# A change to a kernel

A Trainium2 kernel in raw Bass. Each change is traced through the code before it is run; then its result is given, and at the end why.

## The inputs

From the reference program:

~~~python
kernel_name = 'mk_vit_tower_d1_tok_img256_r4_4801e3'
~~~

The reference program's inputs, by name, type and shape:

~~~text
x: float32 [4, 1, 224, 224]
L0_tok_pe_w: float32 [64, 1, 4, 4]
L0_tok_pe_b: float32 [64]
L0_tok_pe_ng: float32 [64]
L0_tok_pe_nb: float32 [64]
L0_tok_n1g: float32 [2, 64]
L0_tok_n1b: float32 [2, 64]
L0_tok_qkv_w: float32 [2, 192, 64]
L0_tok_qkv_b: float32 [2, 192]
L0_tok_rpb: float32 [2, 169, 8]
L0_tok_proj_w: float32 [2, 64, 64]
L0_tok_proj_b: float32 [2, 64]
L0_tok_n2g: float32 [2, 64]
L0_tok_n2b: float32 [2, 64]
L0_tok_w1: float32 [2, 256, 64]
L0_tok_b1: float32 [2, 256]
L0_tok_w2: float32 [2, 64, 256]
L0_tok_b2: float32 [2, 64]
L0_attn_ln1_g: float32 [64]
L0_attn_ln1_b: float32 [64]
L0_attn_qkv_w: float32 [64, 192]
L0_attn_qkv_b: float32 [192]
L0_attn_bias_table: float32 [1023]
L0_attn_scale: float32 []
L0_attn_proj_w: float32 [64, 64]
L0_attn_proj_b: float32 [64]
L0_attn_ln2_g: float32 [64]
L0_attn_ln2_b: float32 [64]
L0_ffn_gamma: float32 [64]
L0_ffn_beta: float32 [64]
L0_ffn_Wr: float32 [64, 8]
L0_ffn_br: float32 [8]
L0_ffn_W1: float32 [8, 64, 128]
L0_ffn_b1: float32 [8, 128]
L0_ffn_W2: float32 [8, 128, 64]
L0_ffn_b2: float32 [8, 64]
~~~

## The kernel

This version passes the check below. Parts that the changes do not touch are left out, as marked.

~~~python
import concourse.bass as bass
from concourse import mybir
from contextlib import ExitStack
F32 = mybir.dt.float32
BF16 = mybir.dt.bfloat16
U32 = mybir.dt.uint32
ALU = mybir.AluOpType
ACT = mybir.ActivationFunctionType
AX = mybir.AxisListType.X
B, HW, C = 4, 56, 64
PAIRS = B // 2
TP = 2 * HW
GW = 8
GROUPS = HW // GW
HALF = GW // 2 * TP
WS, NH, HD = 7, 8, 8
WN = WS * WS
NW = HW // WS
SHIFT = WS // 2
SCALE = HD ** -0.5
SLOT = 64
YW, YH = 66, 59
HP = NH // 2
N = HW * HW
KT = N // TP
QT = N // HALF
QFLAT = 4
KBIAS = 10
TAB = 1023
AK = 96
E, HID = 8, 128
# ... lines 32 to 40 stand in the diff
    "constants_loaded": "constants",
    "tables_loaded": "a stage's tables",
    "mlp_weights_loaded": "the MLP's weights",
    "stored": "the result is in DRAM",
}
SIGNALS = {
    "summed_vector": "VectorE: an even key tile's exponentials are added up",
    "summed_gpsimd": "GpSimd: an odd key tile's exponentials are added up",
    "row_free": "SyncE: the row of denominators is in DRAM",
    "query_set": "VectorE: the next query tile is in the products' buffer",
    "attn_evacuated": "ScalarE: a query tile's outputs and denominators are in SBUF",
    "attn_exponentials": "ScalarE: a key tile's exponentials are in SBUF",
    "attn_scored": "TensorE: a key tile's scores less the maxima",
# ... lines 54 to 69 left out
    "gain_applied": "GpSimd: a group times its gain",
    "gate_scored": "TensorE: a group's router logits",
    "gate_step": "VectorE: a step of the gating",
    "gelu_done": "ScalarE: half of the hidden activations of a half group",
    "hidden_ready": "TensorE: half of the hidden layer of a half group",
    "keys_by_head": "GpSimd: a chunk's keys, block-diagonal by head",
    "keys_evacuated": "the keys have left PSUM",
    "keys_ready": "TensorE: a tile of keys",
    "keys_rounded": "ScalarE: a key tile's high part, and the tile itself",
    "lead_ready": "VectorE: the first logit less the second",
    "maxima_ready": "VectorE: maxima of rows of scores",
    "maximum_moved": "TensorE: the maxima as a row",
# ... lines 82 to 88 stand in the diff
    "output_ready": "GpSimd: a group of the attention's output with gain and bias",
    "outputs_evacuated": "ScalarE: a chunk's outputs are in SBUF",
    "outputs_normalised": "VectorE: outputs over their denominators",
    "outputs_ready": "TensorE: a chunk's outputs",
    "outputs_staged": "GpSimd: a group's outputs are in the projection's buffer",
    "patchT_ready": "VectorE: transposed patches are in SBUF",
    "patches_ready": "VectorE: a group's pixels by patch",
    "patches_transposed": "TensorE: a group's patches, transposed",
    "probs_evacuated": "ScalarE: transposed exponentials are in SBUF",
    "probs_transposed": "TensorE: exponentials, transposed",
    "projected": "TensorE: a group's projection",
    "projection_biased": "VectorE: a group's projection with its bias",
# ... lines 101 to 129 left out
def build(nc, img, out, d):
    d["dens"] = nc.dram_tensor("dens", (B * N,), F32).ap()
    ctx = ExitStack()
    with ctx:
        def sb(name, shape, dt=F32):
            return ctx.enter_context(nc.sbuf_tensor(name, shape, dt))
# ... lines 136 to 138 left out
            def at(self, n):
                return n + self.past
        on = {name: Signal(name) for name in (*LOADS, *SIGNALS)}
        def ended(**counts):
            for name, n in counts.items():
                on[name].past += n
        with nc.Block() as block:
            @block.sync
            def _(e):
                for name in SIGNALS:
                    e.nop(nofuse=True).then_inc(on[name].sem, 1)
        xr = sb("xr", [TP, PAIRS * HW + GW, C])
        ident = sb("ident", [128, 128])
        cols = sb("cols_sb", [128, len(COLS)])
        rows = sb("rows_sb", [TP, len(ROWS), C])
        neghalf = sb("neghalf", [TP, GW])
        cent = sb("cent", [TP, 2, GW, C])
        sq = sb("sq", [TP, GW, C])
        stat = sb("stat", [TP, 5, GW])
        bank = [ctx.enter_context(nc.psum_tensor(f"bank{i}", [128, 512], F32)) for i in range(8)]
        def col(name, p0=0, p1=C):
            return cols[p0:p1, COLS.index(name):COLS.index(name) + 1]
        def row(name, n=GW):
            return rows[:, ROWS.index(name), :].unsqueeze(1).broadcast_to([TP, n, C])
        def group(p, w):
            return xr[:, bass.ds(p * HW + w, GW), :]
        def per_token(ap):
            return ap.unsqueeze(2).broadcast_to([TP, GW, C])
        def norm_vector(e, x, k, n, freed=None, weight=1.0, extra=EPS, copy_out=None):
            e.tensor_reduce(out=stat[:, 0, :], in_=x, axis=AX, op=ALU.add).then_inc(on["summed"].sem, 1)
            e.wait_ge(on["summed"].sem, on["summed"].at(n + 1))
            e.tensor_scalar(stat[:, 1, :], stat[:, 0, :], 1.0 / C, None, ALU.mult).then_inc(on["mean_ready"].sem, 1)
            e.wait_ge(on["mean_ready"].sem, on["mean_ready"].at(n + 1))
            if freed:
                e.wait_ge(freed[0].sem, freed[0].at(freed[1]))
            e.tensor_tensor(cent[:, k], x, per_token(stat[:, 1, :]), ALU.subtract).then_inc(on["centred"].sem, 1)
            e.wait_ge(on["squared"].sem, on["squared"].at(n + 1))
            e.tensor_reduce(out=stat[:, 2, :], in_=sq[:], axis=AX, op=ALU.add).then_inc(on["squares_summed"].sem, 1)
            e.wait_ge(on["squares_summed"].sem, on["squares_summed"].at(n + 1))
            e.tensor_scalar(stat[:, 3, :], stat[:, 2, :], weight / C, extra, ALU.mult, ALU.add).then_inc(on["variance_ready"].sem, 1)
            e.wait_ge(on["rstd_ready"].sem, on["rstd_ready"].at(n + 1))
            e.tensor_tensor(cent[:, k], cent[:, k], per_token(stat[:, 4, :]), ALU.mult).then_inc(on["normalised"].sem, 1)
# ... lines 181 to 186 stand in the diff
        def norm_ended(n):
            ended(summed=n, mean_ready=n, centred=n, squared=n, squares_summed=n, variance_ready=n,
                  rstd_ready=n, normalised=n)
        def transpose_group(e, k, n):
            e.wait_ge(on["normalised"].sem, on["normalised"].at(n + 1))
            e.wait_ge(on["evacuated"].sem, on["evacuated"].at(2 * n))
            e.nop(nofuse=True)
            for half in range(2):
                for w in range(4):
                    last = e.transpose(bank[half][0:C, w * TP:(w + 1) * TP], cent[:, k, half * 4 + w, :],
                                       ident[0:TP, 0:TP])
                last.then_inc(on["transposed"].sem, 1)
# ... lines 199 to 209 left out
        with ExitStack() as part:
# ... lines 211 to 215 left out
            with nc.Block() as block:
                @block.sync
                def _(e):
# ... lines 219 to 223 left out
                    for to, src in loads:
                        e.dma_start(to, src).then_inc(on["constants_loaded"].sem, 16)
                @block.gpsimd
                def _(e):
                    e.memset(neghalf[:], -0.5).then_inc(on["cleared"].sem, 1)
                    e.memset(px[:, :, :, 4 * HW:], 0.0).then_inc(on["cleared"].sem, 1)
                    e.memset(xr[:, PAIRS * HW:, :], 0.0).then_inc(on["cleared"].sem, 1)
                    e.wait_ge(on["cleared"].sem, on["cleared"].at(3))
                    def body(n, p, w, p1, w1):
                        norm_gpsimd(e, n)
                        e.wait_ge(on["normalised"].sem, on["normalised"].at(n + 1))
                        e.tensor_tensor(gained[:], cent[:, p], row("peg"), ALU.mult).then_inc(on["gain_applied"].sem, 1)
                        e.wait_ge(on["gain_applied"].sem, on["gain_applied"].at(n + 1))
                        e.tensor_tensor(group(p, w), gained[:], row("pen"), ALU.add).then_inc(on["embedded"].sem, 1)
                        e.wait_ge(on["embedded"].sem, on["embedded"].at(n + 1))
                    loop_groups(e, body)
                @block.vector
                def _(e):
                    e.wait_ge(on["image_loaded"].sem, on["image_loaded"].at(16 * 5))
                    e.wait_ge(on["constants_loaded"].sem, on["constants_loaded"].at(16 * len(loads)))
                    e.wait_ge(on["cleared"].sem, on["cleared"].at(3))
                    for l in range(BLOCKS):
                        e.tensor_scalar(qbias[:, l:l + 1], col(f"qb{l}"), SCALE, None, ALU.mult).then_inc(on["qbias_ready"].sem, 1)
                    def take_patches(n, p, w):
# ... lines 248 to 251 left out
                        e.tensor_copy(patchT[:, p], bank[2 + p][:, 0:TP]).then_inc(on["patchT_ready"].sem, 1)
                    take_patches(0, 0, 0)
                    def body(n, p, w, p1, w1):
                        take_patches(n + 1, p1, w1)
                        e.wait_ge(on["convolved"].sem, on["convolved"].at(n + 1))
                        e.tensor_tensor(group(p, w), bank[4 + p][0:TP, :].rearrange("q (w c) -> q w c", c=C),
                                             row("peb"), ALU.add).then_inc(on["conv_biased"].sem, 1)
                        e.wait_ge(on["conv_biased"].sem, on["conv_biased"].at(n + 1))
                        e.nop(nofuse=True)
                        norm_vector(e, group(p, w), p, n, freed=(on["embedded"], n))
# ... lines 262 to 266 left out
                def _(e):
                    def convolve(n, p):
                        e.wait_ge(on["patches_ready"].sem, on["patches_ready"].at(n + 1))
                        e.wait_ge(on["patchT_ready"].sem, on["patchT_ready"].at(n))
                        e.transpose(bank[2 + p][:, 0:TP], patches[:].rearrange("q w i -> q (w i)"),
                                         ident[0:TP, 0:TP]).then_inc(on["patches_transposed"].sem, 1)
                        e.wait_ge(on["patchT_ready"].sem, on["patchT_ready"].at(n + 1))
                        e.matmul(bank[4 + p][0:TP, :], patchT[:, p], pew[:], start=True, stop=True).then_inc(on["convolved"].sem, 1)
                    convolve(0, 0)
                    def body(n, p, w, p1, w1):
                        e.wait_ge(on["conv_biased"].sem, on["conv_biased"].at(n))
                        convolve(n + 1, p1)
                    loop_groups(e, body)
            G = PAIRS * GROUPS
# ... lines 281 to 284 left out
        def swin_block(l):
            shift = SHIFT * l
            with ExitStack() as part:
                def psb(name, shape, dt=F32):
                    return part.enter_context(nc.sbuf_tensor(f"{name}_{l}", shape, dt))
# ... lines 290 to 303 left out
                with nc.Block() as block:
                    @block.sync
                    def _(e):
                        for to, src in ((sel[:], d["sel"]), (heads[:], d["heads"]), (vmask[:], d["vmask"]),
                                        (rpb[C:C + WN], d["rpb"][:, l]), (masks[C:C + WN], d["masks"])):
                            e.dma_start(to, src).then_inc(on["tables_loaded"].sem, 16)
                        for k in range(2):
                            for s in range(NW):
                                e.dma_start(qwin[C:C + WN, k, s, 0:WN], d["ident"][0:WN, 0:WN]).then_inc(on["tables_loaded"].sem, 16)
# ... lines 313 to 317 left out
                            e.memset(a, 0.0).then_inc(on["cleared"].sem, 1)
                            e.wait_ge(on["cleared"].sem, on["cleared"].at(i + 1))
# ... lines 320 to 327 left out
                        def body(n, p, w, p1, w1):
                            e.nop(nofuse=True)
                            norm_vector(e, group(p1, w1), p1, n + 1, freed=(on["transposed"], 2 * n))
# ... lines 331 to 336 left out
                        e.wait_ge(on["cleared"].sem, on["cleared"].at(6))
                        norm_scalar(e, 0, 0)
                        def body(n, p, w, p1, w1):
                            norm_scalar(e, p1, n + 1)
                            for half in range(2):
                                e.wait_ge(on["transposed"].sem, on["transposed"].at(2 * n + half + 1))
                                e.nop(nofuse=True)
                                e.activation(yo[0:C, 2 * p:2 * p + 2, bass.ds(w + 4 * half, 4), 0:HW]
                                                  .rearrange("c b w h -> c w b h"),
                                                  bank[half][0:C, 0:HALF].rearrange("c (w b h) -> c w b h", w=4, b=2),
                                                  ACT.Identity, scale=col(f"n1g{l}"), bias=col(f"n1b{l}")).then_inc(on["evacuated"].sem, 1)
# ... lines 348 to 350 left out
                def bias_rows(e, w_edge):
                    for k in range(2):
                        for s in range(NW):
                            to = kbd[C:C + WN, k, s]
# ... lines 355 to 374 left out
                def windows(w_from, w_to):
# ... lines 376 to 386 left out
                    QK, V, S, T, O, D = bank[0], bank[1], (bank[2], bank[3]), (bank[4], bank[5]), bank[6], bank[7]
                    with nc.Block() as block:
# ... lines 389 to 400 left out
                        def _(e):
# ... lines 402 to 430 left out
                                    e.wait_ge(on["outputs_evacuated"].sem, on["outputs_evacuated"].at(n))
# ... lines 432 to 438 left out
                                    last.then_inc(on["outputs_ready"].sem, 1)
                            def main(n, b, w, k, ahead):
# ... lines 441 to 455 left out
                                e.wait_ge(on["outputs_evacuated"].sem, on["outputs_evacuated"].at(n + 1))
# ... lines 457 to 460 left out
                        def _(e):
                            e.nop(nofuse=True).then_inc(on["probs_evacuated"].sem, 2)
                            def head(n, b, w, k):
                                e.wait_ge(on["qk_ready"].sem, on["qk_ready"].at(n + 1))
                                e.activation(qwin[0:C, k].rearrange("c s t -> c (s t)"), QK[0:C, :], ACT.Identity,
                                                  scale=SCALE, bias=qbias[:, l:l + 1]).then_inc(on["queries_evacuated"].sem, 1)
                                e.wait_ge(on["keys_by_head"].sem, on["keys_by_head"].at(n))
                                e.activation(ksb[:].rearrange("c s t -> c (s t)"), QK[C:128, :], ACT.Identity,
                                                  bias=col(f"kb{l}")).then_inc(on["keys_evacuated"].sem, 1)
# ... lines 470 to 472 left out
                            def evacuate(n, g):
                                e.wait_ge(on["probs_transposed"].sem, on["probs_transposed"].at(4 * n + g + 2))
                                e.copy(pT[:, g % 2], T[g % 2][:, :]).then_inc(on["probs_evacuated"].sem, 1)
                            def main(n, b, w, k, ahead):
# ... lines 477 to 485 left out
                                e.wait_ge(on["outputs_ready"].sem, on["outputs_ready"].at(n + 1))
                                e.wait_ge(on["outputs_normalised"].sem, on["outputs_normalised"].at(n))
                                e.copy(osb[:], O[:, :]).then_inc(on["outputs_evacuated"].sem, 1)
                            loop_chunks(e, head, main)
                        @block.vector
                        def _(e):
                            e.nop(nofuse=True).then_inc(on["shifted"].sem, 2)
                            def head(n, b, w, k):
                                e.wait_ge(on["values_ready"].sem, on["values_ready"].at(n + 1))
                                e.tensor_tensor(vbd[:, k, :, :, 0:16].rearrange("t s h c -> t (s h) c"),
                                                     V[:, :].rearrange("t (x c) -> t x c", c=16),
                                                     vmask[:].unsqueeze(1).broadcast_to([128, NW * HP, 16]), ALU.mult).then_inc(on["values_by_head"].sem, 1)
# ... lines 498 to 505 left out
                            def main(n, b, w, k, ahead):
# ... lines 507 to 513 left out
                                e.tensor_tensor(tokens(b, w), slots(osb[:].rearrange("c (s t) -> c s t", s=NW)),
                                                     slots(rden[:].rearrange("c (s t) -> c s t", s=NW)), ALU.mult).then_inc(on["outputs_normalised"].sem, 1)
# ... lines 516 to 539 left out
                with nc.Block() as block:
                    @block.gpsimd
                    def _(e):
                        def body(n, p, w, p1, w1):
                            e.wait_ge(on["projected"].sem, on["projected"].at(n))
                            e.nop(nofuse=True)
                            e.tensor_copy(ost[:, p].rearrange("c w (b h) -> c w b h", b=2),
                                               yo[:, 2 * p:2 * p + 2, bass.ds(w, GW), 0:HW].rearrange("c b w h -> c w b h")).then_inc(on["outputs_staged"].sem, 1)
                        loop_groups(e, body)
                    @block.tensor
                    def _(e):
                        def body(n, p, w, p1, w1):
                            e.wait_ge(on["outputs_staged"].sem, on["outputs_staged"].at(n + 1))
                            e.wait_ge(on["residual_added"].sem, on["residual_added"].at(n))
                            for x in range(GW):
                                last = e.matmul(bank[p][0:TP, C * x:C * (x + 1)], ost[:, p, x], pw[:, l], start=True, stop=True)
                            last.then_inc(on["projected"].sem, 1)
                        loop_groups(e, body)
                    @block.vector
                    def _(e):
                        def body(n, p, w, p1, w1):
                            e.wait_ge(on["projected"].sem, on["projected"].at(n + 1))
                            e.tensor_tensor(group(p, w), group(p, w), bank[p][0:TP, :].rearrange("t (w c) -> t w c", c=C),
                                                 ALU.add).then_inc(on["residual_added"].sem, 1)
                        loop_groups(e, body)
                G = 2 * GROUPS
                ended(outputs_staged=G, projected=G, residual_added=G)
# ... lines 567 to 575 stand in the diff
                        e.dma_start(w1[:], d["w1"][:, l]).then_inc(on["mlp_weights_loaded"].sem, 16)
                        e.dma_start(w2[:], d["w2"][:, l]).then_inc(on["mlp_weights_loaded"].sem, 16)
# ... lines 578 to 621 stand in the diff
                                for f in range(2):
# ... lines 623 to 641 stand in the diff
            def psb(name, shape, dt=F32):
                return part.enter_context(nc.sbuf_tensor(name, shape, dt))
            hT = psb("hT", [128, B, N])
            tok = psb("tok", [C + 1, N])
            kst = psb("kst", [AK, N])
            khi, klo = psb("khi", [128, N], BF16), psb("klo", [128, N], BF16)
            vst = psb("vst", [TP, KT, C])
            qst = psb("qst", [AK, HALF])
            qnext = psb("qnext", [C + 1, HALF])
            ones = psb("ones", [TP, 1])
# ... lines 652 to 664 left out
            with nc.Block() as block:
                @block.sync
                def _(e):
# ... lines 668 to 671 left out
                    for to, src in ((biasT, d["ext"]), (biasQ, d["extq"])):
                        e.dma_start(to[:], bass.AP(src.tensor, 0, [[1, TP], [1, to.shape[1]]])).then_inc(on["tables_loaded"].sem, 16)
# ... lines 674 to 676 left out
                def _(e):
                    for i, (a, v) in enumerate(((kst[C:AK], 0.0), (kst[C:C + 1], 1.0), (qst[C:AK], 0.0),
                                                (ones[:], 1.0), (tok[C:C + 1], 1.0))):
                        e.memset(a, v).then_inc(on["cleared"].sem, 1)
                        e.wait_ge(on["cleared"].sem, on["cleared"].at(i + 1))
# ... lines 682 to 687 left out
                        e.tensor_scalar(t[:, at], bank[2 + i % 2][0:TP, 0:at.stop - at.start], col("last", 0, TP), None,
                                             ALU.subtract).then_inc(on["bias_set"].sem, 1)
                    norm_vector(e, group(0, 0), 0, 0, weight=1 + EPS, extra=EPS ** 2)
                    def body(n, p, w, p1, w1):
                        e.nop(nofuse=True)
                        norm_vector(e, group(p1, w1), p1, n + 1, freed=(on["transposed"], 2 * n), weight=1 + EPS, extra=EPS ** 2)
# ... lines 694 to 696 left out
                def _(e):
                    e.wait_ge(on["tables_loaded"].sem, on["tables_loaded"].at(16 * 9))
                    for i, (t, at) in enumerate(pieces):
                        e.wait_ge(on["bias_set"].sem, on["bias_set"].at(max(i - 1, 0)))
                        e.matmul(bank[2 + i % 2][0:TP, 0:at.stop - at.start], flip[:], t[:, at], start=True, stop=True).then_inc(on["bias_flipped"].sem, 1)
                    loop_groups(e, lambda n, p, w, p1, w1: transpose_group(e, p, n))
                @block.scalar
                def _(e):
                    norm_scalar(e, 0, 0)
                    def body(n, p, w, p1, w1):
                        norm_scalar(e, p1, n + 1)
                        for half in range(2):
                            e.wait_ge(on["transposed"].sem, on["transposed"].at(2 * n + half + 1))
                            e.nop(nofuse=True)
                            e.activation(hT[0:C, 2 * p:2 * p + 2, :].rearrange("c b (h w) -> c w b h", w=HW)
                                              [:, bass.ds(w + 4 * half, 4)],
                                              bank[half][0:C, 0:HALF].rearrange("c (w b h) -> c w b h", w=4, b=2),
                                              ACT.Identity, scale=col("ag"), bias=col("ab")).then_inc(on["evacuated"].sem, 1)
# ... lines 715 to 717 left out
            S, M, X, O = bank[0:4], bank[4:6], bank[6], bank[7]
# ... lines 719 to 738 left out
            with nc.Block() as block:
                @block.sync
                def _(e):
                    with e.Fori(0, B) as b:
                        with e.Fori(0, QT) as q:
# ... lines 744 to 748 left out
                            e.nop(nofuse=True).then_inc(on["row_free"].sem, 1)
                @block.gpsimd
                def _(e):
                    e.nop(nofuse=True).then_inc(on["summed_gpsimd"].sem, 2)
                    def image(b):
                        pass
                    def tile(b, q, Q, U, first, late, then):
                        e.wait_ge(on["denominators_ready"].sem, on["denominators_ready"].at(Q))
                        for t in range(1, KT, 2):
# ... lines 758 to 761 left out
                            else:
                                e.wait_ge(on["summed_gpsimd"].sem, on["summed_gpsimd"].at(KT // 2 * Q + t // 2 + 2))
                                e.tensor_tensor(psum[:, 1], psum[:, 1], pexp[:, t % 4], ALU.add).then_inc(on["summed_gpsimd"].sem, 1)
# ... lines 765 to 911 left out
                def _(e):
# ... lines 913 to 951 left out
                    def tile(b, q, Q, U, first, late, then):
                        def bias(q, U, late, t):
# ... lines 954 to 1001 left out
            with nc.Block() as block:
# ... lines 1003 to 1010 left out
                def _(e):
# ... lines 1012 to 1016 left out
                    def body(n, p, w, p1, w1):
                        stage(n, p, w)
                        norm_gpsimd(e, n)
                        e.wait_ge(on["normalised"].sem, on["normalised"].at(n + 1))
                        e.tensor_tensor(gained[:], cent[:, p], row("a2g"), ALU.mult).then_inc(on["gain_applied"].sem, 1)
                        e.wait_ge(on["gain_applied"].sem, on["gain_applied"].at(n + 1))
                        e.tensor_tensor(raw[:, p], gained[:], row("a2b"), ALU.add).then_inc(on["output_ready"].sem, 1)
                        e.wait_ge(on["output_ready"].sem, on["output_ready"].at(n + 1))
                        e.nop(nofuse=True)
                        e.tensor_tensor(group(p, w), group(p, w), raw[:, p], ALU.add).then_inc(on["residual_added"].sem, 1)
# ... lines 1027 to 1029 left out
                    def body(n, p, w, p1, w1):
                        e.wait_ge(on["outputs_staged"].sem, on["outputs_staged"].at(n + 1))
                        e.wait_ge(on["outputs_normalised"].sem, on["outputs_normalised"].at(n))
                        for x in range(GW):
                            last = e.matmul(bank[p][0:TP, C * x:C * (x + 1)], ost[:, p, x], awp[:], start=True, stop=True)
                        last.then_inc(on["projected"].sem, 1)
# ... lines 1036 to 1040 left out
                def _(e):
# ... lines 1042 to 1044 left out
                    e.tensor_scalar(rden[:, 0:PAIRS * HW], rden[:, 0:PAIRS * HW], col("scale", 0, TP), None, ALU.mult
                                    ).then_inc(on["weights_scaled"].sem, 1)
                    e.wait_ge(on["weights_scaled"].sem, on["weights_scaled"].at(2))
                    def body(n, p, w, p1, w1):
                        e.wait_ge(on["projected"].sem, on["projected"].at(n + 1))
                        e.nop(nofuse=True)
                        e.tensor_tensor(raw[:, p], bank[p][0:TP, :].rearrange("t (w c) -> t w c", c=C),
                                        per_token(rden[:, bass.ds(p * HW + w, GW)]), ALU.mult
                                        ).then_inc(on["outputs_normalised"].sem, 1)
                        e.wait_ge(on["outputs_normalised"].sem, on["outputs_normalised"].at(n + 1))
                        e.tensor_tensor(raw[:, p], raw[:, p], row("apb"), ALU.add).then_inc(on["projection_biased"].sem, 1)
                        e.wait_ge(on["projection_biased"].sem, on["projection_biased"].at(n + 1))
                        norm_vector(e, raw[:, p], p, n, freed=(on["residual_added"], n))
                    loop_groups(e, body)
            G = 2 * GROUPS
# ... lines 1060 to 1062 left out
        with ExitStack() as part:
            def psb(name, shape, dt=F32):
                return part.enter_context(nc.sbuf_tensor(name, shape, dt))
# ... lines 1066 to 1068 left out
            hid = psb("ehid", [HID, 2, E, HALF])
            lg, top = psb("lg", [TP, GW, E]), psb("top", [TP, GW, E])
            at = psb("at", [TP, GW, E], U32)
# ... lines 1072 to 1074 left out
            one = psb("one", [TP, 2, GW, E])
            gate = psb("gate", [TP, 2, GW, E])
            ysb = psb("ysb", [128, 2, E // 2, HALF])
# ... lines 1078 to 1081 left out
            with nc.Block() as block:
                @block.sync
                def _(e):
                    for to, src in ((wr, d["wr"]), (ew1, d["ew1"]), (ew2, d["ew2"]),
                                    (eb2, d["eb2"]),
                                    (number, d["number"].unsqueeze(0).broadcast_to([TP, E]))):
                        e.dma_start(to[:], src).then_inc(on["tables_loaded"].sem, 16)
                    e.wait_ge(on["tables_loaded"].sem, on["tables_loaded"].at(16 * 5))
                @block.gpsimd
                def _(e):
                    e.memset(xn[C:AK], 0.0).then_inc(on["ones_set"].sem, 1)
# ... lines 1093 to 1105 stand in the diff
                        e.tensor_tensor(group(p, w), group(p, w), mix[:, p], ALU.add).then_inc(on["residual_added"].sem, 1)
                    loop_groups(e, body)
                @block.vector
                def _(e):
                    norm_vector(e, group(0, 0), 0, 0, weight=1 + EPS, extra=EPS ** 2)
                    e.wait_ge(on["tables_loaded"].sem, on["tables_loaded"].at(16 * 5))
                    e.nop(nofuse=True).then_inc(on["expert_weighted"].sem, 2)
                    def body(n, p, w, p1, w1):
                        step = STEPS * n
                        e.wait_ge(on["gate_scored"].sem, on["gate_scored"].at(n + 1))
                        e.tensor_copy(lg[:].rearrange("t w e -> t (w e)"), bank[2][0:TP, 0:GW * E]).then_inc(on["gate_step"].sem, 1)
# ... lines 1117 to 1142 left out
                        e.tensor_tensor(gate[:, p], one[:, 0], one[:, 1], ALU.add).then_inc(on["gate_step"].sem, 1)
# ... lines 1144 to 1146 left out
                        def weight(x):
                            e.wait_ge(on["experts_done"].sem, on["experts_done"].at(GW * n + x + 1))
                            e.wait_ge(on["mixed"].sem, on["mixed"].at(GW * n + max(x - 1, 0)))
                            e.tensor_tensor(yw[:, x % 2].rearrange("t (e c) -> t e c", e=E),
                                                 bank[6 + x % 2][0:TP, :].rearrange("t (e c) -> t e c", e=E),
                                                 gate[:, p, x].unsqueeze(2).broadcast_to([TP, E, C]), ALU.mult).then_inc(on["expert_weighted"].sem, 1)
                        weight(0)
                        e.wait_ge(on["residual_added"].sem, on["residual_added"].at(n))
                        for x in range(GW):
# ... lines 1156 to 1158 left out
                            e.tensor_reduce(out=mix[:, p, x], in_=yw[:, x % 2].rearrange("t (e c) -> t c e", e=E), axis=AX,
                                                 op=ALU.add).then_inc(on["mixed"].sem, 1)
                    loop_groups(e, body)
                @block.scalar
                def _(e):
                    e.nop(nofuse=True).then_inc(on["expert_gelu"].sem, 2)
                    def evacuate_tokens(n):
                        for half in range(2):
                            e.wait_ge(on["transposed"].sem, on["transposed"].at(2 * n + half + 1))
                            e.activation(xn[0:C, 4 * half:4 * half + 4].rearrange("c w t -> c (w t)"), bank[half][0:C, 0:HALF],
                                              ACT.Identity, scale=col("fg"), bias=col("fb")).then_inc(on["evacuated"].sem, 1)
                    def evacuate_outputs(n, k):
                        e.wait_ge(on["outputs_ready"].sem, on["outputs_ready"].at(E * n + k + 1))
                        e.activation(ysb[:, k // 4, k % 4], bank[5][:, 0:HALF], ACT.Identity, bias=eb2[:, k % 4:k % 4 + 1]
                                     ).then_inc(on["outputs_evacuated"].sem, 1)
                    evacuate_tokens(0)
                    def body(n, p, w, p1, w1):
                        for i in range(2 * E):
                            e.wait_ge(on["expert_hidden"].sem, on["expert_hidden"].at(2 * E * n + i + 1))
                            e.activation(hid[:, i // E, i % E], bank[3 + i % 2][:, 0:HALF], ACT.Gelu,
                                              bias=col(f"eb{i % E}", 0, 128)).then_inc(on["expert_gelu"].sem, 1)
                            if i >= 3 and i % 2:
                                evacuate_outputs(n, (i - 3) // 2)
                            if i == TANH_AT:
                                e.wait_ge(on["lead_ready"].sem, on["lead_ready"].at(n + 1))
                                e.activation(tanh[:], lead[:], ACT.Tanh, scale=0.5).then_inc(on["tanh_ready"].sem, 1)
                        evacuate_tokens(n + 1)
                        evacuate_outputs(n, E - 1)
                    loop_groups(e, body)
                @block.tensor
                def _(e):
                    e.wait_ge(on["tables_loaded"].sem, on["tables_loaded"].at(16 * 5))
                    e.wait_ge(on["ones_set"].sem, on["ones_set"].at(2))
                    def hidden(n, i):
                        half, x = divmod(i, E)
                        e.wait_ge(on["expert_gelu"].sem, on["expert_gelu"].at(2 * E * n + i + 1))
                        e.matmul(bank[3 + i % 2][:, 0:HALF], ew1[:, x], xn[:, 4 * half:4 * half + 4].rearrange("c w t -> c (w t)"),
                                 start=True, stop=True).then_inc(on["expert_hidden"].sem, 1)
                    def outputs(n, k):
                        half, j = divmod(k, E // 2)
                        e.wait_ge(on["expert_gelu"].sem, on["expert_gelu"].at(2 * E * n + 2 * k + 4))
                        e.wait_ge(on["outputs_evacuated"].sem, on["outputs_evacuated"].at(E * n + k))
# ... lines 1201 to 1203 left out
                        last.then_inc(on["outputs_ready"].sem, 1)
                    def by_token(n, x):
                        e.wait_ge(on["outputs_evacuated"].sem, on["outputs_evacuated"].at(E * n + (4 if x < 4 else 8)))
# ... lines 1207 to 1212 left out
                    def body(n, p, w, p1, w1):
                        e.wait_ge(on["evacuated"].sem, on["evacuated"].at(2 * n + 2))
# ... lines 1215 to 1229 left out
            G = 2 * GROUPS
# ... lines 1231 to 1240 left out
def layouts(i):
    import numpy as np
    t = {k: np.asarray(v) for k, v in i.items()}
    T = lambda k: t["L0_tok_" + k]
    A = lambda k: t["L0_attn_" + k]
    FF = lambda k: t["L0_ffn_" + k]
    f = np.float32
    vec = {"ag": A("ln1_g"), "ab": A("ln1_b"),
           "fg": FF("gamma"), "fb": FF("beta"),
           "scale": np.broadcast_to(A("scale").reshape(1), (128,)),
           "last": np.broadcast_to(A("bias_table")[-1:], (128,))}
# ... lines 1252 to 1257 stand in the diff
        vec[f"eb{q}"] = FF("b1")[q]
# ... lines 1259 to 1265 stand in the diff
    wv = np.concatenate([T("qkv_w")[:, 2 * C:].transpose(2, 0, 1), T("qkv_b")[:, 2 * C:][None]], 0)
    pw = np.zeros((HP, 32, BLOCKS, C), f)
    pw[:, 0:16] = T("proj_w").transpose(2, 0, 1).reshape(HP, 16, BLOCKS, C)
    pw[0, 16] = T("proj_b")
    c, r = np.divmod(np.arange(WN), WS)
    rel = (r[:, None] - r[None, :] + WS - 1) * (2 * WS - 1) + c[:, None] - c[None, :] + WS - 1
    edge = lambda x: (x >= WS - SHIFT).astype(int)
    masks = np.stack([np.where(g[:, None] != g[None, :], f(-100), f(0))
                      for g in (edge(r), edge(c), 2 * edge(r) + edge(c))], 1)
    sel = np.zeros((128, 128), f)
    for q in range(128):
        hp, j = divmod(q, 32)
        sel[32 * hp + (17 if 8 <= j < 16 or j == 17 else 16), q] = 1
    heads = np.zeros((C, NH), f)
    vmask = np.zeros((128, 16), f)
    for h in range(NH):
        heads[HD * h:HD * (h + 1), h] = 1
    vmask[0:64, 0:8] = 1
    vmask[64:128, 8:16] = 1
    table = A("bias_table")
    ext = table[TAB - 1 - np.clip(np.arange(2352 + TP) - 1440, 0, TAB - 1)]
# ... lines 1287 to 1293 stand in the diff
         "wr": np.concatenate([FF("Wr"), FF("br")[None], np.zeros((AK - C - 1, E), f)], 0),
         "ew1": np.concatenate([FF("W1").transpose(1, 0, 2), np.zeros((AK - C, E, HID), f)], 0),
         "ew2": FF("W2").transpose(1, 0, 2), "eb2": FF("b2").reshape(E // 2, 128).T,
         "ext": ext, "flip": np.eye(TP, dtype=f)[::-1], "bias2": np.stack([A("qkv_b")[C:2 * C], A("qkv_b")[0:C]], 1), "extq": extq, "number": np.arange(E, dtype=f)}
    return x
def kernel(**inputs):
    import numpy as np
    import concourse.bacc as bacc
    from concourse.bass_utils import run_bass_kernel_spmd as run
    nc = bacc.Bacc("TRN2", target_bir_lowering=False, num_devices=1)
    arrays = {f"in_{k}": np.ascontiguousarray(v) for k, v in layouts(inputs).items()}
    arrays["in_x"] = np.ascontiguousarray(inputs["x"])
# ... lines 1306 to 1309 left out
~~~

## The check

Each version is built for the chip and then run in the instruction-level simulator with its race detector on. The run must end, and the outputs must be finite and agree with the reference within bounds. A version can fail by a data race, a semaphore race, a deadlock, NaN or inf, wrong values, a read of memory that it has not written, or a refusal by the build. The simulator fills memory that was never written with NaN and refuses most reads of bytes that still belong to an earlier tile.

## Change 1, to the kernel above

~~~diff
--- before.py
+++ after.py
@@ -32,9 +32,9 @@
 EPS = 1e-5
 BLOCKS = 2
 COLS = (["n1g0", "n1b0", "n1g1", "n1b1", "n2g0", "n2b0", "n2g1", "n2b1", "qb0", "kb0", "qb1", "kb1",
-         "ag", "ab", "fg", "fb", "scale", "last"]
+         "ag", "ab", "fg", "fb", "scale", "last", "b20", "b21"]
         + [f"mb{l}{f}" for l in range(2) for f in range(2)] + [f"eb{e}" for e in range(E)])
-ROWS = ["peb", "peg", "pen", "b20", "b21", "apb", "a2g", "a2b"]
+ROWS = ["peb", "peg", "pen", "apb", "a2g", "a2b"]
 LOADS = {
     "denominators_stored": "a query tile's denominators are in DRAM",
     "image_loaded": "pixels and the embedding's weights",
@@ -82,7 +82,6 @@
     "maximum_set": "ScalarE: that row is below the queries",
     "mean_ready": "VectorE: a group's means",
     "mixed": "VectorE: a column's sum over experts",
-    "mlp_biased": "GpSimd: the second layer's bias is added to the residual stream",
     "mlp_ready": "TensorE: a group's MLP output",
     "normalised": "VectorE: a group's normalised tokens",
     "ones_set": "GpSimd: rows and columns of ones",
@@ -181,6 +180,9 @@
         def norm_scalar(e, k, n):
             e.wait_ge(on["centred"].sem, on["centred"].at(n + 1))
             e.activation(sq[:], cent[:, k], ACT.Square).then_inc(on["squared"].sem, 1)
+        def norm_squares(e, k, n):
+            e.wait_ge(on["centred"].sem, on["centred"].at(n + 1))
+            e.tensor_tensor(sq[:], cent[:, k], cent[:, k], ALU.mult).then_inc(on["squared"].sem, 1)
         def norm_gpsimd(e, n):
             e.wait_ge(on["variance_ready"].sem, on["variance_ready"].at(n + 1))
             e.tensor_tensor(stat[:, 4, :], stat[:, 3, :], neghalf[:], ALU.pow).then_inc(on["rstd_ready"].sem, 1)
@@ -567,9 +569,10 @@
             with ExitStack() as part:
                 def psb(name, shape, dt=F32):
                     return part.enter_context(nc.sbuf_tensor(f"{name}_{l}", shape, dt))
-                y = psb("mlp_in", [C, GW, TP])
+                y = psb("mlp_in", [AK, GW, TP])
                 hid = psb("mlp_hid", [128, 2, GW, TP])
-                w1, w2 = psb("w1", [C, 2 * HID]), psb("w2", [128, 2, C])
+                ysb = psb("mlp_out", [128, HALF])
+                w1, w2 = psb("w1", [AK, 2 * HID]), psb("w2", [128, 2, C])
                 with nc.Block() as block:
                     @block.sync
                     def _(e):
@@ -578,44 +581,54 @@
                         e.wait_ge(on["mlp_weights_loaded"].sem, on["mlp_weights_loaded"].at(32))
                     @block.gpsimd
                     def _(e):
+                        e.memset(y[C:AK], 0.0).then_inc(on["cleared"].sem, 1)
+                        e.wait_ge(on["cleared"].sem, on["cleared"].at(1))
+                        norm_squares(e, 0, 0)
                         norm_gpsimd(e, 0)
+                        norm_squares(e, 1, 1)
+                        norm_gpsimd(e, 1)
                         def body(n, p, w, p1, w1_):
-                            norm_gpsimd(e, n + 1)
-                            e.wait_ge(on["centred"].sem, on["centred"].at(n + 1))
-                            e.nop(nofuse=True)
-                            e.tensor_tensor(group(p, w), group(p, w), row(f"b2{l}"), ALU.add).then_inc(on["mlp_biased"].sem, 1)
+                            norm_squares(e, p, n + 2)
+                            norm_gpsimd(e, n + 2)
                         loop_groups(e, body)
                     @block.vector
                     def _(e):
                         norm_vector(e, group(0, 0), 0, 0)
+                        norm_vector(e, group(1, 0), 1, 1)
                         def body(n, p, w, p1, w1_):
                             e.nop(nofuse=True)
-                            norm_vector(e, group(p1, w1_), p1, n + 1, freed=(on["transposed"], 2 * n))
-                            e.wait_ge(on["mlp_biased"].sem, on["mlp_biased"].at(n + 1))
+                            norm_vector(e, group(p, w + GW), p, n + 2, freed=(on["transposed"], 2 * n + 2))
                             e.wait_ge(on["mlp_ready"].sem, on["mlp_ready"].at(n + 1))
-                            e.tensor_tensor(group(p, w), group(p, w), bank[6][0:TP, :].rearrange("t (w c) -> t w c", c=C),
-                                                 ALU.add).then_inc(on["residual_added"].sem, 1)
+                            e.nop(nofuse=True)
+                            halves = group(p, w).rearrange("t (h w) c -> t h w c", h=2)
+                            e.tensor_tensor(halves, halves, bank[7][0:TP, :].rearrange("t (w h c) -> t h w c", h=2, c=C),
+                                            ALU.add).then_inc(on["residual_added"].sem, 1)
                         loop_groups(e, body)
                     @block.scalar
                     def _(e):
-                        norm_scalar(e, 0, 0)
-                        def body(n, p, w, p1, w1_):
-                            norm_scalar(e, p1, n + 1)
+                        def evacuate_tokens(n):
                             for half in range(2):
                                 e.wait_ge(on["transposed"].sem, on["transposed"].at(2 * n + half + 1))
-                                e.activation(y[:, 4 * half:4 * half + 4].rearrange("c w t -> c (w t)"), bank[half][0:C, 0:HALF],
+                                e.activation(y[0:C, 4 * half:4 * half + 4].rearrange("c w t -> c (w t)"), bank[half][0:C, 0:HALF],
                                                   ACT.Identity, scale=col(f"n2g{l}"), bias=col(f"n2b{l}")).then_inc(on["evacuated"].sem, 1)
+                        def gelus(n):
                             for half in range(2):
                                 for f in range(2):
                                     e.wait_ge(on["hidden_ready"].sem, on["hidden_ready"].at(4 * n + 2 * half + f + 1))
                                     e.activation(hid[:, f, 4 * half:4 * half + 4].rearrange("c w t -> c (w t)"),
                                                       bank[2 + 2 * half + f][:, 0:HALF], ACT.Gelu, bias=col(f"mb{l}{f}", 0, 128)).then_inc(on["gelu_done"].sem, 1)
+                        evacuate_tokens(0)
+                        gelus(0)
+                        def body(n, p, w, p1, w1_):
+                            evacuate_tokens(n + 1)
+                            e.wait_ge(on["outputs_ready"].sem, on["outputs_ready"].at(n + 1))
+                            e.activation(ysb[:], bank[6][:, 0:HALF], ACT.Identity, bias=col(f"b2{l}", 0, 128)
+                                         ).then_inc(on["outputs_evacuated"].sem, 1)
+                            gelus(n + 1)
                         loop_groups(e, body)
                     @block.tensor
                     def _(e):
-                        e.wait_ge(on["mlp_weights_loaded"].sem, on["mlp_weights_loaded"].at(32))
-                        def body(n, p, w, p1, w1_):
-                            transpose_group(e, p, n)
+                        def hidden(n):
                             e.wait_ge(on["gelu_done"].sem, on["gelu_done"].at(4 * n))
                             for half in range(2):
                                 e.wait_ge(on["evacuated"].sem, on["evacuated"].at(2 * n + half + 1))
@@ -623,19 +636,31 @@
                                     e.matmul(bank[2 + 2 * half + f][:, 0:HALF], w1[:, HID * f:HID * (f + 1)],
                                                   y[:, 4 * half:4 * half + 4].rearrange("c w t -> c (w t)"),
                                                   start=True, stop=True).then_inc(on["hidden_ready"].sem, 1)
+                        e.wait_ge(on["mlp_weights_loaded"].sem, on["mlp_weights_loaded"].at(32))
+                        e.wait_ge(on["cleared"].sem, on["cleared"].at(1))
+                        transpose_group(e, 0, 0)
+                        hidden(0)
+                        def body(n, p, w, p1, w1_):
+                            transpose_group(e, p1, n + 1)
+                            e.wait_ge(on["gelu_done"].sem, on["gelu_done"].at(4 * n + 4))
+                            e.wait_ge(on["outputs_evacuated"].sem, on["outputs_evacuated"].at(n))
+                            for f in range(2):
+                                for half in range(2):
+                                    last = e.matmul(bank[6][C * half:C * (half + 1), 0:HALF], w2[:, f],
+                                                    hid[:, f, 4 * half:4 * half + 4].rearrange("c w t -> c (w t)"),
+                                                    start=f == 0, stop=f == 1)
+                            last.then_inc(on["outputs_ready"].sem, 1)
+                            hidden(n + 1)
+                            e.wait_ge(on["outputs_evacuated"].sem, on["outputs_evacuated"].at(n + 1))
                             e.wait_ge(on["residual_added"].sem, on["residual_added"].at(n))
-                            for x in range(GW):
-                                if x % 4 == 0:
-                                    e.wait_ge(on["gelu_done"].sem, on["gelu_done"].at(4 * n + (2 if x == 0 else 4)))
-                                for f in range(2):
-                                    last = e.matmul(bank[6][0:TP, C * x:C * (x + 1)], hid[:, f, x], w2[:, f],
-                                                    start=f == 0, stop=f == 1)
+                            for x in range(4):
+                                last = e.transpose(bank[7][0:TP, 128 * x:128 * (x + 1)], ysb[:, TP * x:TP * (x + 1)], ident[:])
                             last.then_inc(on["mlp_ready"].sem, 1)
                         loop_groups(e, body)
                 G = 2 * GROUPS
-                norm_ended(G + 1)
-                ended(mlp_weights_loaded=32, mlp_biased=G, mlp_ready=G, residual_added=G, transposed=2 * G, evacuated=2 * G,
-                      hidden_ready=4 * G, gelu_done=4 * G)
+                norm_ended(G + 2)
+                ended(mlp_weights_loaded=32, mlp_ready=G, residual_added=G, transposed=2 * G + 2, evacuated=2 * G + 2,
+                      hidden_ready=4 * G + 4, gelu_done=4 * G + 4, outputs_ready=G, outputs_evacuated=G, cleared=1)
         swin_block(0)
         swin_block(1)
         with ExitStack() as part:
@@ -1093,13 +1118,10 @@
                     e.wait_ge(on["ones_set"].sem, on["ones_set"].at(1))
                     e.memset(xn[C:C + 1], 1.0).then_inc(on["ones_set"].sem, 1)
                     e.wait_ge(on["ones_set"].sem, on["ones_set"].at(2))
-                    def squares(n, k):
-                        e.wait_ge(on["centred"].sem, on["centred"].at(n + 1))
-                        e.tensor_tensor(sq[:], cent[:, k], cent[:, k], ALU.mult).then_inc(on["squared"].sem, 1)
-                    squares(0, 0)
+                    norm_squares(e, 0, 0)
                     norm_gpsimd(e, 0)
                     def body(n, p, w, p1, w1):
-                        squares(n + 1, p1)
+                        norm_squares(e, p1, n + 1)
                         norm_gpsimd(e, n + 1)
                         e.wait_ge(on["mixed"].sem, on["mixed"].at(GW * (n + 1)))
                         e.nop(nofuse=True)
@@ -1252,6 +1274,7 @@
     for l in range(BLOCKS):
         vec |= {f"n1g{l}": T("n1g")[l], f"n1b{l}": T("n1b")[l], f"n2g{l}": T("n2g")[l], f"n2b{l}": T("n2b")[l],
                 f"qb{l}": T("qkv_b")[l, 0:C], f"kb{l}": T("qkv_b")[l, C:2 * C]}
+        vec[f"b2{l}"] = np.concatenate([T("b2")[l]] * 2, 0)
         for q in range(2):
             vec[f"mb{l}{q}"] = T("b1")[l, 128 * q:128 * (q + 1)]
     for q in range(E):
@@ -1259,7 +1282,7 @@
     cols = np.zeros((128, len(COLS)), f)
     for n, k in enumerate(COLS):
         cols[:len(vec[k]), n] = vec[k]
-    rows = np.stack([T("pe_b"), T("pe_ng"), T("pe_nb"), T("b2")[0], T("b2")[1], A("proj_b"), A("ln2_g"), A("ln2_b")])
+    rows = np.stack([T("pe_b"), T("pe_ng"), T("pe_nb"), A("proj_b"), A("ln2_g"), A("ln2_b")])
     pew = np.zeros((GW, 16, GW, C), f)
     for w in range(GW):
         pew[w, :, w, :] = T("pe_w").reshape(C, 16).T
@@ -1287,7 +1310,7 @@
     extq = table[np.clip(np.arange(2576 + TP), 0, TAB - 1)]
     x = {"cols": cols, "rows": rows, "ident": np.eye(128, dtype=f), "pew": pew.reshape(128, GW * C),
          "wqk": T("qkv_w")[:, 0:2 * C].transpose(2, 0, 1), "wv": wv, "pw": pw.reshape(128, BLOCKS, C),
-         "w1": T("w1").transpose(2, 0, 1), "w2": T("w2").transpose(2, 0, 1).reshape(2, 128, BLOCKS, C).transpose(1, 2, 0, 3),
+         "w1": np.concatenate([T("w1").transpose(2, 0, 1), np.zeros((AK - C, BLOCKS, 2 * HID), f)], 0), "w2": T("w2").transpose(2, 0, 1).reshape(2, 128, BLOCKS, C).transpose(1, 2, 0, 3),
          "awq": A("qkv_w")[:, 0:C], "awk": A("qkv_w")[:, C:2 * C],
          "awv": np.concatenate([A("qkv_w")[:, 2 * C:], A("qkv_b")[2 * C:][None]], 0), "awp": np.concatenate([A("proj_w")] * 2, 0),
          "rpb": T("rpb")[:, rel].transpose(1, 0, 3, 2), "masks": masks, "sel": sel, "heads": heads, "vmask": vmask,
~~~

### Trace

1. Hunks in order.
- `COLS` gains `b20`, `b21`; `ROWS` loses them; `mlp_biased` leaves `SIGNALS`.
- `norm_squares` is defined: it writes `sq` and increments `squared`.
- MLP buffers: `y` and `w1` go from 64 to 96 partitions; `ysb` [128, 448] is new.
- MLP GpSimd: a memset of `y[C:AK]`, then squares and powers two groups ahead.
- MLP VectorE: norms two groups ahead; the residual is read from bank 7 through `halves`.
- MLP ScalarE: evacuation and GELU run one group ahead; `ysb` is filled from bank 6.
- MLP TensorE: `hidden` is split out, outputs go to bank 6 in two partition halves, and transposes go to bank 7.
- `ended` counts change; the FFN uses `norm_squares`; `layouts` changes `vec`, `rows` and `w1`.

2. Tables. `col(...)` looks its name up with `COLS.index`, and the array is filled by `for n, k in enumerate(COLS)`, so inserted names stay consistent. `vec["b2l"]` is `T("b2")[l]` twice, 128 values, read as `col(f"b2{l}", 0, 128)`. `rows` stacks six arrays in the order of the six names in `ROWS`. No printed line still uses `row("b20")` or `mlp_biased`.

3. Are partitions 64 to 95 of `y` and `w1` defined? `e.memset(y[C:AK], 0.0)` covers 32 partitions from 64. TensorE waits on `cleared` at 1 before `hidden(0)`. `w1` is loaded from an array padded with `AK - C` zero rows, and TensorE waits for 32 on `mlp_weights_loaded`. ScalarE only writes `y[0:C]`. The contraction over 96 rows therefore adds zeros.

4. Group indices. G is 14, with n = 0 to 13 and p alternating. VectorE normalises group(0,0), then group(1,0), then in body n `group(p, w + GW)`, which is group n+2. At n = 12 this starts at 48+8 = 56, the first row of pair 1: a dummy value from written memory. At n = 13 it starts at 56+48+8 = 112 and ends at 120. `xr` has PAIRS*HW + GW = 120 rows, and the embedding block did `e.memset(xr[:, PAIRS * HW:, :], 0.0)`. A zero variance gets EPS, so the power stays finite. The read at n = 12 of data added at n = 1 is ordered: TensorE waits on `residual_added` before a later `mlp_ready`, which VectorE waits for.

5. Is `cent[:, p]` overwritten too early? Norm n+2 waits for `transposed` at 2n+2, the second half of group n. For n = 0 that is 2, given by the prologue `transpose_group(e, 0, 0)`; for n = 13 it is 28, given in body 12 by `transpose_group(e, p1, 13)`. GpSimd's read of `cent` precedes `squared`, which VectorE waits for before normalising in place.

6. `sq` and `stat`. GpSimd squares group m after `centred` at m+1, having already waited for `variance_ready` at m, which comes after the reduction of the old `sq`. VectorE rewrites `stat[:, 3]` only after `squared` of the new group, which GpSimd issues after the earlier power; does that order the two? The power of m signals `rstd_ready`, and VectorE waited for it in norm m. `stat[:, 4]` is rewritten after `variance_ready` m+1, while its reader, normalise m, sits earlier on VectorE's queue. The Trainium skill's VectorE page says the next operation, if held, does not start until the pipe has emptied, and its PSUM page says the engine's queue is strict FIFO; the VectorE page's warning concerns a read after an unwaited write. Here the hazard is a write by another engine, made after several later VectorE instructions, waited for on the way, have signalled completion. Closed.

7. ScalarE against TensorE on `y` and `hid`. Body n begins `evacuate_tokens(n + 1)`, overwriting `y`. The preceding `gelus(n)` waited for `hidden_ready` up to 4n+4, so every read by `hidden(n)` is over. `gelus(n + 1)` overwrites `hid` after the wait `outputs_ready` at n+1, carried by the last of the four output matmuls; matmuls complete in program order. Banks 2 to 5 are rewritten by `hidden(n + 1)` after `gelu_done` at 4n+4. Banks 0 and 1 are protected by `evacuated` at 2n+2 inside `transpose_group(e, p1, n + 1)`.

8. Bank 6. For f = 0, half 0 starts on partitions 0 to 63 and half 1 on 64 to 127; f = 1 then adds to each. Does the second `start` clear the first group's bits? The skill's PSUM page puts the zero region at bank times the quadrants written: quadrants 0 and 1 for the first, 2 and 3 for the second. They are independent. Shapes: `w2[:, f]` is [128, 64], the moving operand [128, 448], the output [64, 448], with start partition 0 or 64, both legal column tiles. The contraction spans all 128 rows, so no two row tiles exist. TensorE waits for `outputs_evacuated` at n before writing, so ScalarE is not reading.

9. `ysb` and bank 7. ScalarE writes all of `ysb` from `bank[6][:, 0:HALF]`, every byte of which the four matmuls wrote. TensorE waits for `outputs_evacuated` at n+1, then transposes four [128, 112] slices into `bank[7][0:112, 128x:128x+128]` with the 128-square `ident`; 4*128 = 512 floats, one bank. Overwriting `ysb` in body n+1 follows `outputs_ready` n+2. TensorE reached those matmuls after `normalised` n+3, which VectorE issued after `mlp_ready` n+1, so the transposes are done. Bank 7 is rewritten only after `residual_added` at n.

10. Column meaning. `ysb` partition 64*half + c, column TP*x + t holds token column 4*half + x. After the transpose, bank 7 offset 128x + 64*half + c matches `"t (w h c) -> t h w c"`, and `"t (h w) c"` with h = 2 gives 4h + w. They agree. VectorE has one PSUM input, and three free dimensions [2, 4, 64] fit the 3-D patterns of the tensor-tensor layout. The second-layer bias now enters on `ysb` once per token and channel, replacing the removed GpSimd add.

11. Deadlock, prologue and trip 0. The norms of groups 0 and 1 need only GpSimd, which handles 0 then 1. TensorE transposes 0, ScalarE evacuates, `hidden(0)` runs with `gelu_done` at 0, then `gelus(0)`. In body 0 TensorE needs `normalised` 2 and `evacuated` 2: both given. ScalarE evacuates group 1 and waits for `outputs_ready` 1; TensorE gives it after `gelu_done` 4. `hidden(1)` needs `evacuated` 3 and 4: given before ScalarE's wait. `outputs_evacuated` 1 follows, then `mlp_ready` 1. VectorE's norm 2 needs `transposed` 2, already met. Trip 13: `normalised` 15 comes from VectorE's body 12, ahead of its wait on `mlp_ready` 13. No cycle.

12. Counts. Norms 2+14 = 16 = G+2. `transposed` and `evacuated` 2+28 = 30. `hidden_ready` and `gelu_done` 4*15 = 60 = 4G+4. `outputs_ready`, `outputs_evacuated`, `mlp_ready` and `residual_added` are 14; `cleared` 1. All match `ended`. The windows' own `ended` lines are left out; repeated use of these names there already needs them balanced.

13. FFN. `squares(n + 1, p1)` becomes `norm_squares(e, p1, n + 1)`, with the parameter order k, n respected.

14. Weighing. No fault was found. The riskiest new access is the interleaved accumulation in bank 6 and its reuse, closed by disjoint quadrants and by `e.wait_ge(on["outputs_evacuated"].sem, on["outputs_evacuated"].at(n))`. The forecast is a pass, with residual risk in the unprinted loop and block helpers.

Verdict before the run: it passes the check (chance of passing: 88 in 100).

### Result

The version passed the check.

## Why change 1 passed

A near version failed with a data race:

~~~text
RaceCondition: Serialization hazard (Pool instruction with Q7 core 0 writing SBUF partitions 64-79 then Pool instruction with Q7 core 4 writing SBUF partitions 64-79): the earlier instruction is Pool instruction #161 and engine Pool is only synchronized with Pool instructions through #160 when the current instruction issues; two Q7 cores both reading, or both writing, the same 16 SBUF partitions at the same time can corrupt data and hang the Pool engine (seen on trn2 hardware). Make the Pool engine wait for the earlier instruction's completion before it issues the current one.
Earlier instruction:
[cut]
~~~

From that version to this one:

~~~diff
--- before.py
+++ after.py
@@ -583,4 +583,5 @@
                     def _(e):
                         e.memset(y[C:AK], 0.0).then_inc(on["cleared"].sem, 1)
+                        e.wait_ge(on["cleared"].sem, on["cleared"].at(1))
                         norm_squares(e, 0, 0)
                         norm_gpsimd(e, 0)
~~~

The rule that decides the case comes from the message: two Q7 cores must not write the same 16 SBUF partitions at once, and Pool must wait for the earlier instruction's completion before it issues the next. The GPSIMD skill page supports this: nothing synchronises the cores between consecutive Pool instructions.

The easiest place to break is the new `e.memset(y[C:AK], 0.0)`. It starts at partition 64, so counting from the operand's start core 0 writes 64 to 79. `norm_squares(e, 0, 0)` comes next; it writes `sq[:]` from partition 0 over 112 partitions, so core 4 writes 64 to 79. The buffers differ; the partitions coincide. Its own wait is on `centred`, which VectorE raises without regard to the memset.

What keeps it right is `e.wait_ge(on["cleared"].sem, on["cleared"].at(1))` on GpSimd, the only line by which the near version differs. Without it the run reported core 0 then core 4 writing 64-79, with Pool synchronised only through #160 when #161 was the earlier instruction. The message does not name the pair; it is likely this memset and this square. TensorE's own wait on `cleared` stands in both versions and does not hold Pool back. A chip was not run.

The trace in hindsight. The main risk was missed: step 3 quotes the memset and TensorE's wait on `cleared`, but no step mentions GpSimd's own wait after it, and step 14 names bank 6 as the riskiest access. The pass therefore rests on a check the trace did not make.

Step 9 is false in "which VectorE issued after `mlp_ready` n+1": `normalised` n+3 comes from the norm of group n+2, which body n issues before its wait on `mlp_ready` n+1. What protects `ysb` is TensorE's in-order completion: the transposes of body n precede the matmuls that raise `outputs_ready` n+2.

The result settles, for the simulator, the doubts about bank 6 and about the left-out loop helpers in step 14.

To carry over. When a GpSimd instruction on an operand starting at a nonzero partition is added beside one starting at 0, check that GpSimd itself waits for the first to complete, even if they touch different buffers and another engine already waits.
